# A change to a kernel

A Trainium2 kernel in raw Bass. Each change is traced through the code before it is run; then its result is given, and at the end why.

## The inputs

The reference program's inputs, by name, type and shape:

~~~text
x: float32 [3125, 64]
src: int32 [100000]
dst: int32 [100000]
edge_attr_16: float32 [100000, 16]
edge_attr_32: float32 [100000, 32]
edge_type_3: int32 [100000]
node_type_2: int32 [3125]
L0_gnn_W1: float32 [2, 64, 64]
L0_gnn_b1: float32 [2, 64]
L0_gnn_W2: float32 [2, 64, 64]
L0_gnn_b2: float32 [2, 64]
L0_gnn_W3: float32 [2, 64, 64]
L0_gnn_b3: float32 [2, 64]
L0_gnn_W4: float32 [2, 64, 64]
L0_gnn_b4: float32 [2, 64]
L0_gnn_W5: float32 [3, 16, 64]
L0_gnn_b5: float32 [3, 64]
L1_gnn_We: float32 [32, 64]
L1_gnn_be: float32 [64]
L1_gnn_Wm: float32 [64, 64]
L1_gnn_bm: float32 [64]
~~~

## The kernel

This version passes the check below. Parts that the changes do not touch are left out, as marked.

~~~python
import concourse.bass as bass
from concourse import mybir
from contextlib import ExitStack
N_NODES = 3125
N_EDGES = 100000
C = 64
F0, F1 = 16, 32
T_EDGE = 3
P = 128
NP = 125
NT = N_NODES // NP
CH = 512
TILES = CH // P
CHUNKS = 2 * -(-N_EDGES // (4 * CH))
HALF = CHUNKS * CH
EP = 2 * HALF
# ... lines 17 to 20 left out
DUMP = EP
# ... lines 22 to 24 left out
BOUNDS = (0, 6, 12, 18, 23, 25)
BATCH = 4
NT_DVE = 8
# ... lines 28 to 34 stand in the diff
PAIRS = EACH
SPLIT = 2
KT = (NT + SPLIT - 1) // SPLIT
KHALF = (KT + 1) // 2
PE_J = TILES - 1
PE_EDGES = 2 * P
PAIR_EDGES = 2 * PE_EDGES
RING1 = 4
SLOTS = 4
FEATS1 = 4
ROUND = float(2 ** 23)
MIDDLE = N_NODES // 2
PICK_LEAD = 3
PICK_RING = 6
PICKS = len(range(0, CHUNKS, 2))
UNITS = -(-PICKS // 2)
QUARTERS = (0, 7, 13, 19, NT)
def gnn_program(nc, t, out):
    f32, bf16, f16, i32 = mybir.dt.float32, mybir.dt.bfloat16, mybir.dt.float16, mybir.dt.int32
    ALU, ACT, AX = mybir.AluOpType, mybir.ActivationFunctionType, mybir.AxisListType
    ctx = ExitStack()
    with ctx:
# ... lines 57 to 60 left out
        def sem(name):
            return ctx.enter_context(nc.semaphore(name))
        def sems(name):
            return [sem(f"{name}_{s}") for s in range(2)]
        def scratch(name, shape, dt=f32):
            return nc.dram_tensor(name, shape, dt).ap()
        d_keep = scratch("d_keep", [1, EP], bf16)
        d_pen = scratch("d_pen", [1, EP], bf16)
# ... lines 69 to 75 stand in the diff
        d_x1 = scratch("d_x1", [N_NODES, C])
        d_run1 = scratch("d_run1", [EP + 1, 2 * C])
        d_before = scratch("d_before", [C * HALF, 1])
        d_own = scratch("d_own", [C * HALF, 1])
        ident = sb("ident", [P, P])
# ... lines 81 to 85 left out
        slot_i = sb("slot_i", [P, KT], i32)
        slot_of = sb("slot_of", [P, KT])
        pick_i = sb("pick_i", [P, NT], i32)
        pick_of = sb("pick_of", [NP, NT])
        sel = sb("sel", [P, 2, 3 * C])
        w_nodes = sb("w_nodes", [C + 1, 2, 4 * C])
# ... lines 92 to 96 left out
        xT = late[0:C + 1, :, :, :].rearrange("p i q c -> p (i q c)")[:, 0:N_NODES]
        typed = [sb(f"typed{k}", [P, 2, NT, C]) for k in range(2)]
        x_typed = [b[0:C + 1, :, :, :].rearrange("p a i c -> p (a i c)")[:, 0:N_NODES]
                   for b in typed]
        x_sb = sb("x_sb", [NP, NT, C])
        H_all = sb("H", [P, NT, 4 * C])
        H = H_all[0:NP, :, :]
        node_i = sb("node_i", [P, NT], i32)
# ... lines 105 to 107 left out
        row_i = sb("row_i", [P, NT], i32)
# ... lines 109 to 111 left out
        ntype_all = sb("ntype_i", [NP, N_NODES], i32)
        ntype_i = ntype_all[0:C + 1, :]
# ... lines 114 to 121 left out
        last_i = sb("last_i", [P, NT], i32)
        last1_i = sb("last1_i", [P, NT], i32)
# ... lines 124 to 126 left out
        first_i = sb("first_i", [P, NT], i32)
        mid_i = sb("mid_i", [NP, 2], i32)
        mid = sb("mid", [NP, 2])
        mid_mask = sb("mid_mask", [NP, NT])
# ... lines 131 to 146 left out
        idx = sb("idx", [P, CHUNKS, 2 * TILES], i32)
# ... lines 148 to 156 left out
        inj = [sb(f"inj{s}", [P, TILES, 2 * C]) for s in range(2)]
        keep_late = [sb(f"keep_late{s}", [P, CH], bf16) for s in range(2)]
        h3d = [sb(f"h3d{s}", [P, CH]) for s in range(2)]
        prod = [sb(f"prod{s}", [P, CH]) for s in range(2)]
        q2_sb = [sb(f"q2_sb{s}", [P, CH]) for s in range(2)]
        prob_wide = [sb(f"prob_wide{s}", [P, TILES, 2, C]) for s in range(2)]
        msg = [sb(f"msg{s}", [P, CH]) for s in range(2)]
        run = [sb(f"run{s}", [P, CH]) for s in range(2)]
        score, diff, expo, prob = ([sb(f"{n}{s}", [P, TILES, 2, 1]) for s in range(2)] for n in ("score", "diff", "expo", "prob"))
        top, total, inv = ([sb(f"{n}{s}", [P, TILES, 2]) for s in range(2)] for n in ("top", "total", "inv"))
        stage0 = [sb(f"stage0_{s}", [P, TILES, 2 * C]) for s in range(2)]
        before, y, down, mexp = h3d, q2_sb, msg, run
# ... lines 169 to 171 left out
            taken[0] += cols
            return block1[:, taken[0] - cols:taken[0]]
# ... lines 174 to 185 stand in the diff
        shift = prod[1][0:NP, 0:NP]
        slots, parts = ([zeros[:, :].bitcast(f16)[:, b * PAIR_EDGES:(b + 1) * PAIR_EDGES] for b in at]
                        for at in (range(SLOTS), range(SLOTS, SLOTS + 2)))
        hot = [b[0:NP, :].bitcast(bf16).rearrange("p (k e) -> p k e", k=KT) for b in (late_all, edge_lists)]
        table = [ntype_all[:, :].bitcast(bf16)[:, q * 2 * KT * C:(q + 1) * 2 * KT * C].rearrange("p (i c) -> p i c", c=C)
# ... lines 191 to 193 left out
        table0 = [part.rearrange("p (i c) -> p i c", c=2 * C)
                  for part in (both_parts[:, 0:NT * 2 * C], both_parts[:, NT * 2 * C:2 * NT * 2 * C], ntype_all[:, :].bitcast(bf16)[:, 0:NT * 2 * C])]
        left0 = typed[1][0:NP, :, :, :].rearrange("p a i c -> p (a i c)").rearrange("p (i c) -> p i c", c=2 * C)
        feat1 = feat + featm
        relu = relu + [prod[0][:, :]]
# ... lines 199 to 202 left out
        sq, centred = H[:, :, 2 * C:3 * C], H[:, :, 3 * C:4 * C]
# ... lines 204 to 208 left out
        got1 = H[:, :, 0:2 * C].rearrange("p i (q c) -> p i q c", q=2)
# ... lines 210 to 212 left out
        cross_all = prod[1][:, 0:2 * C]
        cross_sums = cross_all[0:NP, :].rearrange("p (q c) -> p q c", q=2)
        base = typed[1][0:NP, 0, :, :]
        wide = [pb(f"wide{s}", 2 * CH) for s in range(2)]
        bank = [pb(f"bank{b}", CH) for b in range(4)]
        q_sum = [wide[0][:, s * CH:(s + 1) * CH] for s in range(2)]
        p_pick = [wide[1][:, s * CH:(s + 1) * CH] for s in range(2)]
        p_inj, p_num, p_prob, p_out0 = bank
# ... lines 221 to 226 stand in the diff
        s_typed, s_proj, s_sel = sem("s_typed"), sem("s_proj"), sem("s_sel")
        s_h24, s_h3, s_rowlists, s_lists = sem("s_h24"), sem("s_h3"), sem("s_rowlists"), sem("s_lists")
        s_row_i, s_end, s_shift = sem("s_row_i"), sem("s_end"), sem("s_shift")
        s_first_i, s_last_i, s_injzero, s_inj = sem("s_first_i"), sem("s_last_i"), sem("s_injzero"), sem("s_inj")
        s_fix, s_fixed, s_mbcol, s_mbps, s_mb_i = sem("s_fix"), sem("s_fixed"), sem("s_mbcol"), sem("s_mbps"), sem("s_mb_i")
        s_vec, s_fix_row = sem("s_vec"), sem("s_fix_row")
        s_idx = sems("s_idx")
        got_rows = [sem(f"got_rows_{b}") for b in range(RING)]
# ... lines 235 to 242 left out
        s_cut, s_square, s_squared, s_var, s_sqrt, s_x1, s_x1_out = (sem("s_cut"), sem("s_square"), sem("s_squared"),
                                                                      sem("s_var"), sem("s_sqrt"), sem("s_x1"), sem("s_x1_out"))
        s_got = [sem(f"s_got_{g}") for g in range(GROUPS)]
        z_ready, relu_ready = sems("z_ready"), sems("relu_ready")
        first_ready, before_ready, y_ready, own_relu = sems("first_ready"), sems("before_ready"), sems("y_ready"), sems("own_relu")
        updown_ready, decay_ready, expm_ready = sems("updown_ready"), sems("decay_ready"), sems("expm_ready")
        mexp_ready, s_run, n_run, max_out = sems("mexp_ready"), sems("s_run"), sems("n_run"), sems("max_out")
# ... lines 250 to 256 stand in the diff
        s_mb, s_maxwide, s_maxps, s_dmx, s_wgt = (sem("s_mb"), sem("s_maxwide"),
                                                                  sem("s_maxps"), sem("s_dmx"), sem("s_wgt"))
        s_feats, s_fT, s_fTsb, s_y = sem("s_feats"), sem("s_fT"), sem("s_fTsb"), sem("s_y")
# ... lines 260 to 268 left out
        def batches(g):
            return [(g, n, a, min(a + BATCH, size(g))) for n, a in enumerate(range(0, size(g), BATCH))]
        batches_to = [sum(len(batches(k)) for k in range(g)) for g in range(GROUPS + 1)]
        def tiles_of(c):
            return PE_J if c % 2 == 0 else TILES
        def rows_of_stage0(b):
            return 16 * 2 * tiles_of(b) * len(range(b, CHUNKS, RING))
        copies0 = [len(range(s, UNITS, 2)) for s in range(2)]
        slots0 = [16 * len(range(b, UNITS, SLOTS)) for b in range(SLOTS)]
# ... lines 278 to 284 stand in the diff
        @block.sync
        def _(sp):
# ... lines 287 to 301 stand in the diff
                sp.dma_start(w5[b:b + T_EDGE * F0, b:b + C], t["W5"].rearrange("t f h -> (t f) h")).then_inc(s_weights, 16)
                sp.dma_start(w5[b + T_EDGE * F0:b + T_EDGE * (F0 + 1), b:b + C], t["b5"]).then_inc(s_weights, 16)
                sp.dma_start(we[b:b + F1, b:b + C], t["We"]).then_inc(s_weights, 16)
                sp.dma_start(we[b + F1:b + F1 + 1, b:b + C], t["be"]).then_inc(s_weights, 16)
            sp.dma_start(wm[0:C, :], t["Wm"]).then_inc(s_weights, 16)
# ... lines 307 to 318 stand in the diff
            sp.dma_start(d_run1[EP:EP + 1, C:2 * C], zeros[0:1, 0:C]).then_inc(s_lists, 16)
            of_node = d_h24.rearrange("(i p) c -> p i c", i=NT)
            sp.wait_ge(s_sel, NT)
            for a, b in ((0, WHOLE), (WHOLE, NP)):
                sp.dma_start(of_node[a:b], H[a:b, :, C:3 * C]).then_inc(s_h24, 16)
            def load_features0(s, r, of_edge):
                wait(sp, masked[s], r)
                for h in range(2):
                    sp.dma_start(types[s][h * C:(h + 1) * C, :],
                                 d_type[:, bass.ds(of_edge[h], CH)].to_broadcast([C, CH])).then_inc(feat_in[s], 16)
                    sp.dma_start(feat[s][h * C:h * C + T_EDGE * F0, :],
                                 t["ea16x3T"][:, bass.ds(of_edge[h], CH)]).then_inc(feat_in[s], 16)
            def load_keep(s, r, of_edge):
                wait(sp, keep_copied[s], r)
                wait(sp, h3_ready[s], r)
                for h in range(2):
                    sp.dma_start(keep[s][h * C:(h + 1) * C, :],
                                 d_keep[:, bass.ds(of_edge[h], CH)].to_broadcast([C, CH])).then_inc(keep_in[s], 16)
            def load_inj(s, r, of_inj):
                wait(sp, injT[s], r)
                sp.dma_start(inj[s][:, :, :], d_inj[bass.ds(of_inj, 2 * CH), :]
                             .rearrange("(p j h) c -> p j (h c)", j=TILES, h=2)).then_inc(inj_in[s], 16)
            def halves(c):
                return [c * CH, c * CH + HALF]
            sp.wait_ge(s_lists, 96)
# ... lines 344 to 361 stand in the diff
                    load_pick(c // 4 + SLOTS)
                load_features0(s, r, halves(c))
                load_inj(s, r, c * (2 * CH))
                load_keep(s, r, halves(c))
            def load_slots(u):
                if u >= SLOTS:
                    sp.wait_ge(hot_ready[u % 2], 2 * (UNITS + (u - SLOTS) // 2 + 1))
                sp.dma_start(slots[u % SLOTS], d_slot[2 * u:2 * u + 2, :].rearrange("(o a) e -> o (a e)", o=1)
                             .to_broadcast([P, PAIR_EDGES])).then_inc(slots_in[u % SLOTS], 16)
            def load_parts(u):
# ... lines 372 to 379 stand in the diff
                load_parts(u)
            for s in range(2):
                sp.wait_ge(stored[s], 16 * (CHUNKS // 2))
            sp.dma_start(cut0[:, :], d_run0[CUT_ROW:CUT_ROW + 1, :].to_broadcast([NP, C])).then_inc(s_cut, 16)
# ... lines 384 to 389 left out
            def load_pen(s, r, of_edge):
                sp.wait_ge(s_lists, 96)
                wait(sp, before_ready[s], r)
                for h in range(2):
                    sp.dma_start(keep[s][h * C:(h + 1) * C, :],
                                 d_pen[:, bass.ds(of_edge[h], CH)].to_broadcast([C, CH])).then_inc(keep_in[s], 16)
# ... lines 396 to 404 left out
            for c in range(CHUNKS):
                if c % 2 == 0 and c // 2 + SLOTS < PAIRS:
                    load_slots(c // 2 + SLOTS)
# ... lines 408 to 415 left out
            sp.dma_start(cut1[:, :, :], d_run1[CUT_ROW:CUT_ROW + 1, :].rearrange("a (q c) -> a q c", q=2).to_broadcast([NP, 2, C])).then_inc(s_cut, 16)
# ... lines 417 to 421 left out
        def _(pool):
            pool.iota(node_i[:, :], pattern=[[1, NT]], base=0, channel_multiplier=NT).then_inc(s_iota, 1)
# ... lines 424 to 429 stand in the diff
                pool.memset(feat[s][:, :], 1.0).then_inc(s_ones, 1)
            pool.memset(ones[:, :], 1.0).then_inc(s_ones, 1)
            pool.wait_ge(s_row_i, 1)
            for i in range(NT):
                pool.indirect_dma_start(out=found_all[:, i, :], out_offset=None, in_=t["dst"],
                                        in_offset=bass.IndirectOffsetOnAxis(ap=row_i[:, i:i + 1], axis=0)).then_inc(s_got[group_of(i)], 16)
            def gather0(c):
                if c in (0, RING):
                    pool.wait_ge(s_idx[c // RING], 16)
                if c == 2:
                    pool.wait_ge(s_end, 1)
                if c >= RING:
                    pool.wait_ge(q2_ready[c % 2], (c - RING) // 2 + 1)
                for h in range(2):
                    for j in range(tiles_of(c)):
                        at = h * TILES + j
                        pool.indirect_dma_start(out=ring[c % RING][:, j, h, :], out_offset=None, in_=d_h24,
                                                in_offset=bass.IndirectOffsetOnAxis(ap=idx[:, c, at:at + 1], axis=0)).then_inc(got_rows[c % RING], 16)
            def gather1(c):
                if c >= RING1:
                    pool.wait_ge(z_ready[c % 2], (c - RING1) // 2 + 1)
                for h in range(2):
                    for j in range(PE_J):
                        at = h * TILES + j
                        pool.indirect_dma_start(out=rows1[c % RING1][:, j, h, :], out_offset=None, in_=d_x1,
                                                in_offset=bass.IndirectOffsetOnAxis(ap=idx[:, c, at:at + 1], axis=0)).then_inc(got_rows[c % RING1], 16)
# ... lines 456 to 458 left out
            pool.wait_ge(s_injzero, 16 * ZEROS)
            pool.wait_ge(s_first_i, 1)
            for i in range(NT):
                pool.indirect_dma_start(out=d_inj, out_offset=bass.IndirectOffsetOnAxis(ap=first_i[:, i:i + 1], axis=0),
                                        in_=H_all[:, i, 3 * C:4 * C], in_offset=None).then_inc(s_inj, 16)
# ... lines 464 to 469 left out
            for i in range(NT):
                pool.indirect_dma_start(out=got0_all[:, i, :], out_offset=None, in_=d_run0,
                                        in_offset=bass.IndirectOffsetOnAxis(ap=last_i[:, i:i + 1], axis=0)).then_inc(s_got[group_of(i)], 16)
# ... lines 473 to 485 left out
            for i in range(NT):
                pool.indirect_dma_start(out=H_all[:, i, 0:2 * C], out_offset=None, in_=d_run1,
# ... lines 488 to 500 stand in the diff
                act.activation(sign[n % 2][:, :], keys[:, :], ACT.Sign, bias=node_half[:, i:i + 1],
                               accum_out=full_rows[:, i:i + 1]).then_inc(s_signs, 1)
            for i in range(NT):
                act.wait_ge(s_proj, i + 1)
                act.activation(H[:, i, C:3 * C], bank[i % 4][0:NP, 0:2 * C], ACT.Copy).then_inc(s_sel, 1)
            for i in range(NT):
                act.wait_ge(s_proj, NT + i + 1)
# ... lines 508 to 524 stand in the diff
                act.wait_ge(diff_ready[s], r + 1)
                act.activation(expo[s][:, :, :, :], diff[s][:, :, :, :], ACT.Exp).then_inc(exps_ready[s], 1)
            def widen(s, r, c):
                act.wait_ge(prob_ready[s], r + 1)
                wait(act, probT[s], r)
                act.activation(prob_wide[s][:, :, :, :], prob[s][:, :, :, :].to_broadcast([P, TILES, 2, C]),
                               ACT.Copy).then_inc(wide_ready[s], 1)
            def copy_keep(s, r, c):
                act.wait_ge(keep_in[s], 32 * (r + 1))
                wait(act, run_ready[s], r)
                act.activation(keep_late[s][:, :], keep[s][:, :], ACT.Copy).then_inc(keep_copied[s], 1)
            def copy_q2(s, r, c):
                act.wait_ge(q2_ready[s], r + 1)
                wait(act, msg_ready[s], r)
                act.activation(q2_sb[s][:, :], q_sum[s], ACT.Copy).then_inc(q2_copied[s], 1)
            def copy_picked(u):
                act.wait_ge(picked[1], u + 1)
                wait(act, q2_ready[0], 2 * (u - PICK_RING + 1))
                act.activation(picked_sb[u % PICK_RING][:, 0:columns_of(u)], p_pick[u % 2][:, 0:columns_of(u)], ACT.Copy).then_inc(own_ready[u % 2], 1)
            def store0(s, r, c):
                act.wait_ge(runT[s], r + 1)
                wait(act, stored[s], 16 * r)
                act.activation(stage0[s][:, :, :].rearrange("p j c -> p (j c)"), p_out0[:, :], ACT.Copy).then_inc(staged[s], 1)
                act.wait_ge(staged[s], r + 1)
                act.dma_start(d_run0[bass.ds(2 * CH * c, 2 * CH), :].rearrange("(p j h) c -> p j (h c)", j=TILES, h=2),
                              stage0[s][:, :, :]).then_inc(stored[s], 16)
# ... lines 551 to 571 left out
            act.activation(table[0][:, 0:NT, :], x1, ACT.Copy).then_inc(s_rounded, 1)
            act.wait_ge(s_left, 3)
            act.activation(table[1][:, 0:NT, :], across, ACT.Copy).then_inc(s_rounded, 1)
# ... lines 575 to 597 left out
            def store1(s, r, c):
                act.wait_ge(stored[s], 16 * (EACH + r))
                for q in range(2):
                    act.wait_ge(runT[s], EACH + 2 * r + q + 1)
                    act.activation(stage1[s][:, :, :, q, :], p_out1[:, q * CH:(q + 1) * CH].rearrange("p (j h c) -> p j h c", j=TILES, h=2),
                                   ACT.Copy).then_inc(staged[s], 1)
                act.wait_ge(staged[s], EACH + 2 * r + 2)
                act.dma_start(d_run1[bass.ds(2 * CH * c, 2 * CH), :].rearrange("(p j h) c -> p (j h c)", j=TILES, h=2),
# ... lines 606 to 616 left out
            for g in range(GROUPS):
                if g >= 2:
                    act.wait_ge(s_y, g - 1)
                for _, n, a, b in batches(g):
                    act.wait_ge(s_fT, batches_to[g] + n + 1)
                    act.activation(featsT[g % 2][n][0:C, 0:(b - a) * NP], bank[n][0:C, 0:(b - a) * NP], ACT.Copy).then_inc(s_fTsb, 1)
# ... lines 623 to 637 stand in the diff
                    ins = pe.matmul(bank[(NT + i) % 4][0:NP, 0:2 * C], x_typed[k][:, i:N_NODES:NT],
# ... lines 639 to 661 stand in the diff
                rows = [ring[c % RING][:, j, :, :].rearrange("p h c -> p (h c)") for j in range(TILES)]
                for j in range(tiles_of(c)):
                    ins = pe.matmul(q_sum[s][:, j:CH:TILES], rows[j][:, which:4 * C:2], ident[:, :], is_transpose=True,
                                    start=False, stop=True, skip_group_check=True)
                if c % 2 == 0:
                    for h in range(2):
                        at = c % 4 // 2 * PE_EDGES + h * P
                        ins = pe.matmul(q_sum[s][:, PE_J:CH:TILES], sel[:, which, (1 - h) * C:(3 - h) * C], picked_sb[c // 4 % PICK_RING][:, at:at + P],
                                        start=False, stop=True, skip_group_check=True)
                return ins
            def pick0(u, quarter):
                s, b, cols = u % 2, quarter // 2, columns_of(u)
# ... lines 674 to 676 left out
                for k in range(QUARTERS[quarter], QUARTERS[quarter + 1]):
                    for n in range(3):
                        ins = pe.matmul(p_pick[s][:, 0:cols], table0[n][:, k, :], hot0[b][:, k - b * KT, 0:cols],
# ... lines 680 to 682 left out
            def project0(s, r, c):
# ... lines 684 to 686 left out
                pe.wait_ge(got_rows[c % RING], 16 * 2 * tiles_of(c) * (c // RING + 1))
# ... lines 688 to 690 left out
            def turn_inj(s, r, c):
# ... lines 692 to 694 left out
                for j in range(TILES):
                    ins = pe.matmul(p_inj[:, j:CH:TILES], inj[s][:, j, :], ident[:, :], is_transpose=True,
# ... lines 697 to 700 left out
                add_rows(s, c, 0).then_inc(q2_ready[s], 1)
            def numerator(s, r, c):
# ... lines 703 to 710 stand in the diff
                ins.then_inc(num_ready[s], 1)
            def turn_prob(s, r, c):
# ... lines 713 to 715 left out
                for j in range(TILES):
                    ins = pe.matmul(p_prob[:, j:CH:TILES], prob_wide[s][:, j, :, :].rearrange("p h c -> p (h c)"), ident[:, :],
                                    is_transpose=True, start=True, stop=True)
                ins.then_inc(probT[s], 1)
            def turn_run(s, r, c):
# ... lines 721 to 728 stand in the diff
                ins.then_inc(runT[s], 1)
            pe.wait_ge(s_left, 2)
# ... lines 731 to 733 left out
            for c in range(-1, CHUNKS - 2):
                u, quarter = (c + 1) // 4 + PICK_LEAD, (c + 1) % 4
                if u < UNITS:
# ... lines 737 to 743 left out
            def project1(s, r, c):
# ... lines 745 to 748 left out
                pe.wait_ge(got_rows[c % RING1], rows_of_stage0(c % RING1) + 16 * 2 * PE_J * (c // RING1 + 1))
                for j in range(PE_J):
                    pe.matmul(p_m[c % 3][:, j:CH:TILES], rows1[c % RING1][:, j, :, :].rearrange("p h c -> p (h c)"), ident[:, :],
                              is_transpose=True, start=False, stop=True, skip_group_check=True)
# ... lines 753 to 759 left out
            def pick(u, half):
                s = u % 2
                pe.wait_ge(hot_ready[s], 2 * (UNITS + u // 2) + half + 1)
# ... lines 763 to 770 left out
            def turn1(s, r, c):
                for q, (src, ready) in enumerate(((run_s[s], s_run[s]), (run_n[s], n_run[s]))):
# ... lines 773 to 775 left out
                    for j in range(TILES):
                        ins = pe.matmul(p_out1[:, q * CH + j * P:q * CH + (j + 1) * P], src[:, j:CH:TILES], ident[:, :],
                                        is_transpose=True, start=True, stop=True)
# ... lines 779 to 813 left out
        def _(dve):
            linked = [0]
            def then(ins):
                linked[0] += 1
                ins.then_inc(s_vec, 1)
                dve.wait_ge(s_vec, linked[0])
            def nodes_of(ap):
                return ap.unsqueeze(2).to_broadcast([NP, ap.shape[1], C])
            def channels_of(ap, tiles=NT):
                return ap.unsqueeze(1).to_broadcast([NP, tiles, C])
            def edge_row(edge):
                then(dve.tensor_scalar(in_row[:, :], edge[:, :], float(HALF), float(1 - 2 * HALF), ALU.is_ge, ALU.mult))
                then(dve.scalar_tensor_tensor(tmp_n[:, :], edge[:, :], 2.0, in_row[:, :], ALU.mult, ALU.add))
            dve.memset(zeros[:, :], 0.0).then_inc(s_zeros, 1)
            dve.wait_ge(s_iota, 4)
# ... lines 829 to 857 stand in the diff
            dve.tensor_copy(type_r[:, :], type_i[:, :]).then_inc(s_rowlists, 1)
            then(dve.tensor_copy(mid[:, :], mid_i[:, :]))
            then(dve.tensor_tensor(mid_same[:, :], mid[:, 0:1], mid[:, 1:2], ALU.is_equal))
            then(dve.tensor_scalar(mid_mask[:, :], node[:, :], mid[:, 1:2], None, ALU.is_equal))
            then(dve.tensor_scalar(cross[:, :], node[:, :], mid[:, 1:2], mid_same[:, :], ALU.is_equal, ALU.mult))
            then(dve.tensor_scalar(not_cross[:, :], cross[:, :], -1.0, 1.0, ALU.mult, ALU.add))
# ... lines 864 to 885 stand in the diff
                                        accum_out=in_row[:, i:i + 1])
                if i % 4 == 3 or i == NT - 1:
                    then(ins)
            dve.scalar_tensor_tensor(end[:, :], full_rows[:, :], float(ROW), in_row[:, :], ALU.mult, ALU.add).then_inc(s_end, 1)
# ... lines 890 to 893 left out
            then(dve.tensor_scalar(last_row[:, :], tmp_n[:, :], float(-EP), None, ALU.add))
            then(dve.scalar_tensor_tensor(tmp_n[:, :], last[:, :], float(-HALF), cross[:, :], ALU.add, ALU.mult))
# ... lines 896 to 901 left out
            then(dve.tensor_tensor(tmp_n[:, :], tmp_n[:, :], has_edges[:, :], ALU.mult))
# ... lines 903 to 905 left out
            dve.tensor_copy(first_i[0:NP, :], tmp_n[:, :]).then_inc(s_first_i, 1)
            dve.wait_ge(s_h3, 1)
            dve.tensor_copy(fix[0:1, :], bank[0][0:1, 0:C]).then_inc(s_fix_row, 1)
            dve.wait_ge(s_mbps, 1)
            dve.tensor_scalar(cross_i[:, :], bank[2][:, 0:1], 2.0, 1.0, ALU.mult, ALU.add)
            dve.tensor_tensor(mb_i[:, :], bank[2][0:C, 0:1], lane[:, :], ALU.add).then_inc(s_mb_i, 1)
# ... lines 912 to 914 left out
            dve.tensor_scalar(last1_i[0:NP, :], last_row[:, :], float(EP), None, ALU.add).then_inc(s_last_i, 1)
# ... lines 916 to 927 left out
            dve.tensor_tensor(left0, H[:, :, C:3 * C], table0[0], ALU.subtract).then_inc(s_left, 1)
            dve.wait_ge(s_rounded, 2)
            dve.tensor_tensor(table0[2], left0, table0[1], ALU.subtract).then_inc(s_left, 1)
            def one_hot0(u, quarter):
                b, cols = quarter // 2, columns_of(u)
                if quarter == 0:
                    dve.wait_ge(slots_in[u % SLOTS], 16 * (u // SLOTS + 1))
# ... lines 935 to 939 left out
            def score_parts(s, r, c):
# ... lines 941 to 947 left out
                dve.tensor_tensor(diff[s][:, :, :, :], score[s][:, :, :, :], top[s][:, :, :].unsqueeze(3), ALU.subtract).then_inc(diff_ready[s], 1)
            def mask(s, r, c):
                dve.wait_ge(feat_in[s], 16 * 4 * (r + 1))
                wait(dve, q4_ready[s], r)
                dve.scalar_tensor_tensor(featm[s][:, :], types[s][:, :], type_of_row[:, :], feat[s][:, :],
                                         ALU.is_equal, ALU.mult).then_inc(masked[s], 1)
            def expand(s, r, c):
# ... lines 955 to 958 left out
                dve.tensor_tensor_scan(h3d[s][:, :], keep[s][:, :], p_inj[:, :], h3d[1 - s][:, CH - 1:CH],
                                       ALU.mult, ALU.add).then_inc(h3_ready[s], 1)
            def products(s, r, c):
# ... lines 962 to 964 left out
                dve.scalar_tensor_tensor(prod[s][:, :], h3d[s][:, :], 0.25, q_sum[s], ALU.mult, ALU.mult).then_inc(prod_ready[s], 1)
            def probabilities(s, r, c):
# ... lines 967 to 972 left out
                dve.tensor_tensor(prob[s][:, :, :, :], expo[s][:, :, :, :], inv[s][:, :, :].unsqueeze(3), ALU.mult).then_inc(prob_ready[s], 1)
            def message_sums(s, r, c):
                dve.wait_ge(probT[s], r + 1)
                dve.wait_ge(q2_copied[s], r + 1)
                dve.tensor_tensor(p_prob[:, :], p_prob[:, :], q2_sb[s][:, :], ALU.mult).then_inc(msg_ready[s], 1)
# ... lines 978 to 982 left out
                dve.tensor_tensor_scan(run[s][:, :], keep_late[s][:, :], p_prob[:, :], run[1 - s][:, CH - 1:CH],
                                       ALU.mult, ALU.add).then_inc(run_ready[s], 1)
# ... lines 985 to 999 left out
            def layer_norm(src, g, first):
# ... lines 1001 to 1003 left out
                dve.tensor_tensor(centred[:, at, :], src, nodes_of(mean[:, at]), ALU.subtract).then_inc(s_square, 1)
                dve.wait_ge(s_squared, first + g + 1)
                then(dve.tensor_reduce(var[:, at], sq[:, at, :], AX.X, ALU.add))
                dve.tensor_scalar(var[:, at], var[:, at], 1.0 / C, LN_EPS, ALU.mult, ALU.add).then_inc(s_var, 1)
# ... lines 1008 to 1016 left out
            def one_hot(u, half):
                s = u % 2
                if half == 0:
                    dve.wait_ge(slots_in[u % SLOTS], slots0[u % SLOTS] + 16 * (u // SLOTS + 1))
                    dve.wait_ge(picked[s], UNITS + u // 2)
                for k in range(half * KHALF, KT if half else KHALF):
                    ins = dve.tensor_scalar(hot[s][:, k, :], slots[u % SLOTS][0:NP, :], slot_of[0:NP, k:k + 1], None, ALU.is_equal)
                ins.then_inc(hot_ready[s], 1)
            def of_part(u):
                s = u % 2
                dve.wait_ge(parts_in[s], 16 * (u // 2 + 1))
                dve.wait_ge(picked[s], UNITS + u // 2 + 1)
                wait(dve, z_ready[1], u - 1)
                dve.scalar_tensor_tensor(own[s], parts[s], half_sum[:, 1:2], p_hot[s], ALU.is_equal, ALU.mult).then_inc(own_ready[s], 1)
            for q in range(3):
                then(dve.memset(table[q][:, NT:, :], 0.0))
            for u in range(2):
# ... lines 1034 to 1039 stand in the diff
            dve.tensor_tensor(acc[:, :, :], acc[:, :, :], across, ALU.add).then_inc(s_ones1, 1)
            dve.wait_ge(s_ones1, 1)
            for g in range(GROUPS):
# ... lines 1043 to 1048 left out
            dve.tensor_tensor(across, x1, table[0][:, 0:NT, :], ALU.subtract).then_inc(s_left, 1)
            dve.wait_ge(s_rounded, 4)
            dve.tensor_tensor(table[2][:, 0:NT, :], across, table[1][:, 0:NT, :], ALU.subtract).then_inc(s_left, 1)
            def maxima(s, r, c):
# ... lines 1053 to 1066 left out
                dve.tensor_tensor(y[s][:, :], p_m[c % 3][:, :], before[s][:, :], ALU.subtract).then_inc(y_ready[s], 1)
            def summands(s, r, c):
                dve.wait_ge(expm_ready[s], r + 1)
                dve.wait_ge(before_ready[s], r + 1)
                dve.scalar_tensor_tensor(mexp[s][:, :], p_m[c % 3][:, :], EPS, expm[s][:, :],
                                         ALU.add, ALU.mult).then_inc(mexp_ready[s], 1)
            def sums(s, r, c):
# ... lines 1074 to 1078 left out
                dve.tensor_tensor_scan(run_s[s][:, :], p_decay[:, :], expm[s][:, :], run_s[1 - s][:, CH - 1:CH],
                                       ALU.mult, ALU.add).then_inc(s_run[s], 1)
# ... lines 1081 to 1083 left out
                dve.tensor_tensor_scan(run_n[s][:, :], p_decay[:, :], mexp[s][:, :], run_n[1 - s][:, CH - 1:CH],
                                       ALU.mult, ALU.add).then_inc(n_run[s], 1)
# ... lines 1086 to 1100 left out
            dve.tensor_copy(max_ab_wide[:, :, :], max_ab[:, 0:2].unsqueeze(2).to_broadcast([C, 2, NP])).then_inc(s_maxwide, 1)
# ... lines 1102 to 1104 left out
            dve.tensor_tensor(dmx[:, :, :], mx[:, :, :], mm[:, :].unsqueeze(1).to_broadcast([NP, 2, C]), ALU.subtract).then_inc(s_dmx, 1)
# ... lines 1106 to 1177 left out
~~~

## The check

Each version is built for the chip and then run in the instruction-level simulator with its race detector on. The run must end, and the outputs must be finite and agree with the reference within bounds. A version can fail by a data race, a semaphore race, a deadlock, NaN or inf, wrong values, a read of memory that it has not written, or a refusal by the build. The simulator fills memory that was never written with NaN and refuses most reads of bytes that still belong to an earlier tile.

## Change 1, to the kernel above

~~~diff
--- before.py
+++ after.py
@@ -28,7 +28,8 @@
 RING = 8
 AHEAD = 6
 ZEROS = 28
-ZEROS_EARLY = 10
+ZEROS_EARLY = 8
+FIRST = 6 * NP
 WHOLE = NP // 16 * 16
 BIG = 1e30
 EACH = CHUNKS // 2
@@ -69,7 +70,7 @@
         d_type = scratch("d_type", [1, EP], bf16)
         d_slot = scratch("d_slot", [CHUNKS, PE_EDGES], f16)
         d_part = scratch("d_part", [CHUNKS, PE_EDGES], f16)
-        d_pick = scratch("d_pick", [PICKS, PE_EDGES], f16)
+        d_pick = scratch("d_pick", [4 * UNITS, PE_EDGES], f16)
         d_h24 = scratch("d_h24", [N_NODES, 2 * C])
         d_inj = scratch("d_inj", [EP + P * NT, C])
         d_run0 = scratch("d_run0", [EP + 1, C])
@@ -174,12 +175,11 @@
         expm, run_s, run_n = ([carve(CH) for s in range(2)] for _ in range(3))
         stage1 = [carve(TILES * 4 * C).rearrange("p (j h q c) -> p j h q c", j=TILES, h=2, q=2) for s in range(2)]
         relu = [carve(CH) for s in range(2)]
-        columns = stage0[0][:, :, :].rearrange("p j c -> p (j c)")[:, 0:4 * CHUNKS].rearrange("p (q h c) -> p q h c", q=2, h=2)
-        whole, rest = (stage0[1][:, :, :].rearrange("p j c -> p (j c)")[:, q * 2 * CHUNKS:(q + 1) * 2 * CHUNKS]
-                       .rearrange("p (h c) -> p h c", h=2) for q in range(2))
-        node_columns = prod[0][:, 0:2 * CHUNKS].rearrange("p (h c) -> p h c", h=2)
+        src_rows = [b[:, :].bitcast(i32)[0:CHUNKS, :].rearrange("c (p k) -> c p k", k=2 * TILES) for b in q2_sb]
+        pair_of = stage0[0][:, :, :].rearrange("p j c -> p (j c)")[0:CHUNKS, 0:PE_EDGES]
+        whole, rest = (stage0[1][:, :, :].rearrange("p j c -> p (j c)")[0:CHUNKS, q * PE_EDGES:(q + 1) * PE_EDGES] for q in range(2))
         slot_rows = msg[0][:, :].bitcast(f16)[0:CHUNKS, 0:2 * PE_EDGES]
-        pick_rows = msg[0][:, :].bitcast(f16)[0:PICKS, 2 * PE_EDGES:3 * PE_EDGES]
+        pick_rows = msg[0][:, :].bitcast(f16)[0:CHUNKS, 2 * PE_EDGES:3 * PE_EDGES]
         picked_all = typed[1][:, :, :, :].rearrange("p a i c -> p (a i c)")
         picked_sb = [picked_all[:, u * PAIR_EDGES:(u + 1) * PAIR_EDGES] for u in range(PICK_RING)]
         pick_slots = [msg[b // 2][:, :].bitcast(f16)[:, b % 2 * PAIR_EDGES:(b % 2 + 1) * PAIR_EDGES] for b in range(SLOTS)]
@@ -221,6 +221,7 @@
         p_m, p_decay, p_out1 = bank[0:3], bank[3], wide[0]
         p_hot = [wide[1][:, s * CH:(s + 1) * CH] for s in range(2)]
         s_const, s_nodes, s_edges = sem("s_const"), sem("s_nodes"), sem("s_edges")
+        s_w24, s_w31 = sem("s_w24"), sem("s_w31")
         s_wzero, s_weights, s_ones = sem("s_wzero"), sem("s_weights"), sem("s_ones")
         s_keys, s_iota, s_zeros = sem("s_keys"), sem("s_iota"), sem("s_zeros")
         s_half, s_signs = sem("s_half"), sem("s_signs")
@@ -250,7 +251,7 @@
         s_ones1 = sem("s_ones1")
         feat1_in = feat_in + inj_in
         feat1_base = [64 * EACH, 64 * EACH, 16 * EACH, 16 * EACH]
-        s_columns, s_columnsT, s_slot_rows, s_slots = sem("s_columns"), sem("s_columnsT"), sem("s_slot_rows"), sem("s_slots")
+        s_slot_rows, s_slots = sem("s_slot_rows"), sem("s_slots")
         s_rounded, s_left = sem("s_rounded"), sem("s_left")
         slots_in, parts_in = [sem(f"slots_in_{b}") for b in range(SLOTS)], sems("parts_in")
         hot_ready, picked, own_ready = sems("hot_ready"), sems("picked"), sems("own_ready")
@@ -278,7 +279,10 @@
         def columns_of(u):
             return min(2, PICKS - 2 * u) * PE_EDGES
         def rows_of_unit(u):
-            return d_pick[2 * u:min(2 * u + 2, PICKS), :].rearrange("(o a) e -> o (a e)", o=1).to_broadcast([P, columns_of(u)])
+            n = columns_of(u) // PE_EDGES
+            return d_pick.rearrange("(u a b) e -> b u a e", a=2, b=2)[0, u:u + 1, 0:n, :].to_broadcast([P, n, PE_EDGES])
+        def slots_of_unit(u):
+            return pick_slots[u % SLOTS][:, 0:columns_of(u)].rearrange("p (a e) -> p a e", e=PE_EDGES)
         def wait(eng, semaphore, count):
             if count > 0:
                 eng.wait_ge(semaphore, count)
@@ -287,15 +291,21 @@
             sp.dma_start(keys[:, :], t["keys"].to_broadcast([NP, ROWS])).then_inc(s_keys, 16)
             sp.dma_start(xT[0:C], t["xT"]).then_inc(s_nodes, 16)
             sp.dma_start(ntype_i[:, :], t["node_type"].to_broadcast([C + 1, N_NODES])).then_inc(s_nodes, 16)
+            for name, a, b in (("3", 3 * C, 4 * C), ("1", 0, C)):
+                sp.dma_start(w_nodes[0:C, :, a:b], t["W" + name].rearrange("t f h -> f t h")).then_inc(s_w31, 16)
+                sp.dma_start(w_nodes[C:C + 1, :, a:b], t["b" + name].rearrange("(a t) h -> a t h", a=1)).then_inc(s_w31, 16)
+            all_idx = t["src"].rearrange("(c p) k -> p c k", p=P)
             sp.dma_start(dst_i[:, :], t["dst"].rearrange("a b -> (a b)").rearrange("(p k) -> p k", p=P)).then_inc(s_edges, 16)
             sp.dma_start(prev_i[:, :], t["dst_prev"]).then_inc(s_edges, 16)
             sp.dma_start(type_i[:, :], t["etype"]).then_inc(s_edges, 16)
-            all_idx = t["src"].rearrange("(c p) k -> p c k", p=P)
-            sp.dma_start(idx[:, 0:RING, :], all_idx[:, 0:RING, :]).then_inc(s_idx[0], 16)
+            sp.dma_start(mid_i[:, :], t["mid"].to_broadcast([NP, 2])).then_inc(s_edges, 16)
+            of_chunk = t["src"].rearrange("(c p) k -> c p k", p=P)
+            for b in range(2):
+                sp.dma_start(src_rows[b], of_chunk[:, b * C:(b + 1) * C, :]).then_inc(s_const, 16)
             sp.dma_start(ident[:, :], t["ident"]).then_inc(s_const, 16)
             sp.dma_start(half_sum[:, :], t["half_sum"]).then_inc(s_const, 16)
             sp.dma_start(type_of_row[:, :], t["type_of_row"]).then_inc(s_const, 16)
-            sp.dma_start(x_sb[:, :, :], t["x"].rearrange("(p i) c -> p i c", i=NT)).then_inc(s_const, 16)
+            sp.dma_start(idx[:, 0:RING, :], all_idx[:, 0:RING, :]).then_inc(s_idx[0], 16)
             sp.wait_ge(s_wzero, 2)
             for h in range(2):
                 b = h * C
@@ -307,12 +317,17 @@
             sp.dma_start(wm[C:C + 1, :], t["bm"]).then_inc(s_weights, 16)
             flat = d_inj[0:EP, :].rearrange("(z p r) c -> z p (r c)", z=ZEROS, p=P)
             sp.wait_ge(s_zeros, 1)
-            sp.wait_ge(s_nodes, 16 * 8)
+            sp.wait_ge(s_nodes, 32)
+            sp.wait_ge(s_w24, 32)
             for z in range(ZEROS_EARLY):
                 sp.dma_start(flat[z], zeros[:, :]).then_inc(s_injzero, 16)
             sp.wait_ge(s_rowlists, 3)
             for dst, src in ((d_keep, keep_r), (d_pen, pen_r), (d_type, type_r)):
                 sp.dma_start(dst.rearrange("a (p b) -> (a p) b", p=P), src[:, :]).then_inc(s_lists, 16)
+            sp.wait_ge(s_slot_rows, 4)
+            sp.dma_start(d_pick[0:CHUNKS, :], pick_rows).then_inc(s_slots, 16)
+            for n, rows in enumerate((d_slot, d_part)):
+                sp.dma_start(rows, slot_rows[:, n * PE_EDGES:(n + 1) * PE_EDGES]).then_inc(s_slots, 16)
             sp.wait_ge(s_ones, 3)
             sp.dma_start(d_run0[EP:EP + 1, :], zeros[0:1, 0:C]).then_inc(s_lists, 16)
             sp.dma_start(d_run1[EP:EP + 1, 0:C], ones[0:1, 0:C]).then_inc(s_lists, 16)
@@ -344,18 +359,24 @@
             for c in range(2):
                 load_features0(c, 0, halves(c))
                 load_keep(c, 0, halves(c))
+            sp.wait_ge(s_slots, 48)
+            for u in range(SLOTS):
+                sp.dma_start(slots_of_unit(u), rows_of_unit(u)).then_inc(slots_in[u], 16)
             sp.wait_ge(s_h24, 32)
             for z in range(ZEROS_EARLY, ZEROS):
                 sp.dma_start(flat[z], zeros[:, :]).then_inc(s_injzero, 16)
+            sp.wait_ge(s_injzero, 16 * ZEROS)
+            sp.dma_start(idx[:, RING:CHUNKS, :], all_idx[:, RING:CHUNKS, :]).then_inc(s_idx[1], 16)
             def load_pick(u):
                 sp.wait_ge(hot_ready[1], 2 * (u - SLOTS + 1))
-                sp.dma_start(pick_slots[u % SLOTS][:, 0:columns_of(u)], rows_of_unit(u)).then_inc(slots_in[u % SLOTS], 16)
+                sp.dma_start(slots_of_unit(u), rows_of_unit(u)).then_inc(slots_in[u % SLOTS], 16)
             sp.wait_ge(s_fix_row, 1)
             sp.wait_ge(s_inj, 16 * NT)
             sp.dma_start(d_inj[1:2, :], fix[0:1, :]).then_inc(s_fixed, 16)
             sp.wait_ge(s_fixed, 16)
             for c in range(2):
                 load_inj(c, 0, c * (2 * CH))
+            sp.dma_start(x_sb[:, :, :], t["x"].rearrange("(p i) c -> p i c", i=NT)).then_inc(s_fixed, 16)
             for c in range(2, CHUNKS):
                 s, r = c % 2, c // 2
                 if c % 4 == 2 and c // 4 + SLOTS < UNITS:
@@ -372,8 +393,6 @@
                 sp.wait_ge(own_ready[u % 2], copies0[u % 2] + u // 2)
                 sp.dma_start(parts[u % 2], d_part[2 * u:2 * u + 2, :].rearrange("(o a) e -> o (a e)", o=1)
                              .to_broadcast([P, PAIR_EDGES])).then_inc(parts_in[u % 2], 16)
-            sp.wait_ge(s_slots, 48)
-            sp.wait_ge(s_injzero, 16 * ZEROS)
             for u in range(SLOTS):
                 load_slots(u)
             for u in range(2):
@@ -424,6 +443,9 @@
             pool.iota(lane_i[:, :], pattern=[[0, 1]], base=0, channel_multiplier=HALF).then_inc(s_iota, 1)
             pool.iota(slot_i[:, :], pattern=[[1, KT]], base=0, channel_multiplier=KT).then_inc(s_iota, 1)
             pool.iota(pick_i[:, :], pattern=[[NP, NT]], base=0, channel_multiplier=1).then_inc(s_iota, 1)
+            pool.wait_ge(s_iota, 4)
+            pool.memset(xT[C:C + 1], 1.0).then_inc(s_iota, 1)
+            pool.wait_ge(s_iota, 5)
             pool.memset(w5[:, :], 0.0).then_inc(s_wzero, 1)
             pool.memset(we[:, :], 0.0).then_inc(s_wzero, 1)
             for s in range(2):
@@ -488,13 +510,10 @@
                                         in_offset=bass.IndirectOffsetOnAxis(ap=last1_i[:, i:i + 1], axis=0)).then_inc(s_got[group_of(i)], 16)
         @block.scalar
         def _(act):
-            for name, a, b in (("24", C, 3 * C), ("3", 3 * C, 4 * C), ("1", 0, C)):
-                act.dma_start(w_nodes[0:C, :, a:b], t["W" + name].rearrange("t f h -> f t h")).then_inc(s_nodes, 16)
-                act.dma_start(w_nodes[C:C + 1, :, a:b], t["b" + name].rearrange("(a t) h -> a t h", a=1)).then_inc(s_nodes, 16)
-            act.dma_start(mid_i[:, :], t["mid"].to_broadcast([NP, 2])).then_inc(s_keys, 16)
-            act.dma_start(idx[:, RING:CHUNKS, :], t["src"].rearrange("(c p) k -> p c k", p=P)[:, RING:CHUNKS, :]).then_inc(s_idx[1], 16)
+            act.dma_start(w_nodes[0:C, :, C:3 * C], t["W24"].rearrange("t f h -> f t h")).then_inc(s_w24, 16)
+            act.dma_start(w_nodes[C:C + 1, :, C:3 * C], t["b24"].rearrange("(a t) h -> a t h", a=1)).then_inc(s_w24, 16)
             act.wait_ge(s_half, 1)
-            act.wait_ge(s_keys, 32)
+            act.wait_ge(s_keys, 16)
             for n, i in enumerate(range(NT_DVE, NT)):
                 if n >= 2:
                     act.wait_ge(s_signs, n - 1)
@@ -508,17 +527,7 @@
                 act.activation(H[:, i, :].rearrange("p (q c) -> p q c", q=4)[:, 0::3, :],
                                bank[(NT + i) % 4][0:NP, 0:2 * C].rearrange("p (q c) -> p q c", q=2), ACT.Copy).then_inc(s_sel, 1)
             act.wait_ge(s_sel, 2 * NT)
-            act.wait_ge(s_columnsT, 1)
-            act.activation(slot_rows, bank[3][0:CHUNKS, 0:2 * PE_EDGES], ACT.Copy).then_inc(s_slot_rows, 1)
-            act.activation(pick_rows, bank[1][0:PICKS, 0:PE_EDGES], ACT.Copy).then_inc(s_slot_rows, 1)
-            act.wait_ge(s_slot_rows, 2)
-            act.dma_start(d_pick, pick_rows).then_inc(s_slots, 16)
-            for n, rows in enumerate((d_slot, d_part)):
-                act.dma_start(rows, slot_rows[:, n * PE_EDGES:(n + 1) * PE_EDGES]).then_inc(s_slots, 16)
             act.activation(table0[0], H[:, :, C:3 * C], ACT.Copy).then_inc(s_rounded, 1)
-            act.wait_ge(s_slots, 48)
-            for u in range(SLOTS):
-                act.dma_start(pick_slots[u][:, :], rows_of_unit(u)).then_inc(slots_in[u], 16)
             act.wait_ge(s_left, 1)
             act.activation(table0[1], left0, ACT.Copy).then_inc(s_rounded, 1)
             def exponents(s, r, c):
@@ -623,15 +632,17 @@
                 square_and_root(g, GROUPS)
         @block.tensor
         def _(pe):
-            pe.wait_ge(s_nodes, 16 * 8)
-            pe.wait_ge(s_typed, 2)
+            pe.wait_ge(s_w24, 32)
             for i in range(NT):
+                if i * NP in (0, FIRST):
+                    pe.wait_ge(s_typed, 4 if i else 2)
                 if i >= 4:
                     pe.wait_ge(s_sel, i - 3)
                 for k in range(2):
                     ins = pe.matmul(bank[i % 4][0:NP, 0:2 * C], x_typed[k][:, i * NP:(i + 1) * NP], w_nodes[:, k, C:3 * C],
                                     start=(k == 0), stop=(k == 1))
                 ins.then_inc(s_proj, 1)
+            pe.wait_ge(s_w31, 64)
             for i in range(NT):
                 pe.wait_ge(s_sel, NT + i - 3)
                 for k in range(2):
@@ -639,23 +650,15 @@
                                     w_nodes[:, k, :].rearrange("p (q c) -> p q c", q=4)[:, 0::3, :], start=(k == 0), stop=(k == 1))
                 ins.then_inc(s_proj, 1)
             pe.wait_ge(s_sel, 2 * NT)
-            pe.wait_ge(s_const, 16 * 4)
-            pe.wait_ge(s_columns, 1)
-            for n in range(4):
-                pe.matmul(bank[3][0:CHUNKS, n * P:(n + 1) * P], columns[:, n // 2, n % 2, :], ident[:, :], is_transpose=True,
-                          start=True, stop=True)
-            for h in range(2):
-                ins = pe.matmul(bank[1][0:PICKS, h * P:(h + 1) * P], node_columns[:, h, 0:CHUNKS:2], ident[:, :], is_transpose=True,
-                                start=True, stop=True)
-            ins.then_inc(s_columnsT, 1)
-            for i in range(NT):
-                ins = pe.matmul(bank[0][0:1, 0:C], mid_mask[:, i:i + 1], H[:, i, 3 * C:4 * C], start=(i == 0), stop=(i == NT - 1))
-            ins.then_inc(s_h3, 1)
+            pe.wait_ge(s_const, 16 * 5)
             pe.wait_ge(s_end, 1)
             pe.matmul(wide[0][0:NP, 0:1], shift, end[:, NT - 1:NT], start=True, stop=True).then_inc(s_shift, 1)
             pe.wait_ge(s_ones, 3)
             pe.wait_ge(s_mbcol, 1)
             pe.matmul(bank[2][:, 0:1], ones[:, :], mb_col[:, :], start=True, stop=True).then_inc(s_mbps, 1)
+            for i in range(NT):
+                ins = pe.matmul(bank[0][0:1, 0:C], mid_mask[:, i:i + 1], H[:, i, 3 * C:4 * C], start=(i == 0), stop=(i == NT - 1))
+            ins.then_inc(s_h3, 1)
             pe.wait_ge(s_weights, 16 * 10)
             pe.wait_ge(s_mb_i, 1)
             def add_rows(s, c, which):
@@ -703,8 +706,6 @@
                 pe.wait_ge(prod_ready[s], r + 1)
                 if c > 0:
                     pe.wait_ge(score_ready[1 - s], r + s)
-                else:
-                    pe.wait_ge(s_slot_rows, 2)
                 for j in range(TILES):
                     ins = pe.matmul(p_num[:, j * P:(j + 1) * P], prod[s][:, j:CH:TILES], ident[:, :], is_transpose=True,
                                     start=True, stop=True)
@@ -721,8 +722,6 @@
                 pe.wait_ge(run_ready[s], r + 1)
                 if c > 0:
                     pe.wait_ge(staged[1 - s], r + s)
-                else:
-                    pe.wait_ge(s_slot_rows, 1)
                 for j in range(TILES):
                     ins = pe.matmul(p_out0[:, j * P:(j + 1) * P], run[s][:, j:CH:TILES], ident[:, :], is_transpose=True,
                                     start=True, stop=True)
@@ -829,29 +828,31 @@
             dve.tensor_copy(lane[:, :], lane_i[:, :])
             then(dve.tensor_copy(node[:, :], node_i[0:NP, :]))
             dve.tensor_scalar(node_half[:, :], node[:, :], -1.0, -0.5, ALU.mult, ALU.add).then_inc(s_half, 1)
-            then(dve.memset(xT[C:C + 1], 1.0))
-            then(dve.memset(H_all[96:P, :, 3 * C:4 * C], 0.0))
-            then(dve.memset(row_i[:, :], 0))
-            then(dve.memset(last_i[:, :], 0))
-            then(dve.memset(last1_i[:, :], 0))
-            then(dve.tensor_scalar(first_i[:, :], node_i[:, :], float(DUMP), None, ALU.add))
-            dve.wait_ge(s_nodes, 16 * 8)
-            w24 = w_nodes[:, :, C:3 * C].rearrange("p t (c n) -> p t c n", n=2)
-            then(dve.tensor_tensor(w24[:, :, :, 0], w24[:, :, :, 0], w24[:, :, :, 1], ALU.subtract))
-            for k in range(2):
-                dve.scalar_tensor_tensor(x_typed[k], ntype_i[:, :], float(k), xT, ALU.is_equal, ALU.mult).then_inc(s_typed, 1)
-            dve.wait_ge(s_keys, 32)
+            dve.wait_ge(s_keys, 16)
             for i in range(NT_DVE):
                 ins = dve.tensor_scalar(le[i % 4][:, :], keys[:, :], node[:, i:i + 1], 0.0, ALU.is_le, ALU.add,
                                         accum_out=full_rows[:, i:i + 1])
                 if i % 4 == 3:
                     then(ins)
+            then(dve.memset(row_i[:, :], 0))
+            then(dve.memset(H_all[96:P, :, 3 * C:4 * C], 0.0))
+            dve.wait_ge(s_nodes, 32)
+            dve.wait_ge(s_iota, 5)
+            dve.wait_ge(s_w24, 32)
+            w24 = w_nodes[:, :, C:3 * C].rearrange("p t (c n) -> p t c n", n=2)
+            then(dve.tensor_tensor(w24[:, :, :, 0], w24[:, :, :, 0], w24[:, :, :, 1], ALU.subtract))
+            for a, b in ((0, FIRST), (FIRST, N_NODES)):
+                for k in range(2):
+                    dve.scalar_tensor_tensor(x_typed[k][:, a:b], ntype_i[:, a:b], float(k), xT[:, a:b], ALU.is_equal, ALU.mult).then_inc(s_typed, 1)
             then(dve.memset(mb_col[:, :], 0.0))
             dve.wait_ge(s_signs, NT - NT_DVE)
             then(dve.tensor_scalar(full_rows[:, NT_DVE:NT], full_rows[:, NT_DVE:NT], -0.5, ROWS / 2, ALU.mult, ALU.add))
             dve.tensor_copy(row_i[0:NP, :], full_rows[:, :]).then_inc(s_row_i, 1)
             then(dve.memset(start[:, :], 0.0))
-            dve.wait_ge(s_edges, 48)
+            then(dve.memset(last_i[:, :], 0))
+            then(dve.memset(last1_i[:, :], 0))
+            then(dve.tensor_scalar(first_i[:, :], node_i[:, :], float(DUMP), None, ALU.add))
+            dve.wait_ge(s_edges, 64)
             dve.tensor_tensor(keep_r[:, :], dst_i[:, :], prev_i[:, :], ALU.is_equal).then_inc(s_rowlists, 1)
             then(dve.tensor_tensor(dst_step[:, :], prev_i[:, :], dst_i[:, :], ALU.subtract))
             dve.tensor_scalar(pen_r[:, :], dst_step[:, :], BIG, None, ALU.mult).then_inc(s_rowlists, 1)
@@ -864,22 +865,24 @@
             def rounded(ap):
                 then(dve.tensor_scalar(ap, ap, ROUND, None, ALU.add))
                 then(dve.tensor_scalar(ap, ap, -ROUND, None, ALU.add))
-            dve.wait_ge(s_const, 16 * 4)
+            dve.wait_ge(s_const, 16 * 5)
+            edge = [b[:, :, PE_J:2 * TILES:TILES].rearrange("c p h -> c h p") for b in src_rows]
+            def part(ap, b):
+                return ap.rearrange("c (h p) -> c h p", h=2)[:, :, b * C:(b + 1) * C]
+            for b in range(2):
+                dve.tensor_scalar(part(pick_rows, b), edge[b], float(-MIDDLE), None, ALU.add).then_inc(s_slot_rows, 1)
+                then(dve.tensor_scalar(part(whole, b), edge[b], 1.0 / NT, -0.5 + 0.5 / NT, ALU.mult, ALU.add))
+            rounded(whole)
+            for b in range(2):
+                then(dve.scalar_tensor_tensor(part(rest, b), part(whole, b), float(-NT), edge[b], ALU.mult, ALU.add))
+            then(dve.tensor_scalar(pair_of, rest, 0.5, -0.25, ALU.mult, ALU.add))
+            rounded(pair_of)
+            dve.scalar_tensor_tensor(slot_rows[:, 0:PE_EDGES], whole, float(KT), pair_of, ALU.mult, ALU.add).then_inc(s_slot_rows, 1)
+            dve.scalar_tensor_tensor(slot_rows[:, PE_EDGES:2 * PE_EDGES], pair_of, -2.0, rest, ALU.mult, ALU.add).then_inc(s_slot_rows, 1)
+            then(dve.tensor_scalar(pick_of[:, :], pick_i[0:NP, :], float(-MIDDLE), None, ALU.add))
             then(dve.memset(prod[1][:, 0:P], 0.0))
             then(dve.tensor_copy(shift[:, 1:NP], ident[0:NP, 0:NP - 1]))
-            dve.tensor_copy(slot_of[:, :], slot_i[:, :])
-            for n in range(2):
-                dve.wait_ge(s_idx[n], 16)
-            edge = idx[:, :, PE_J:2 * TILES:TILES].rearrange("p c h -> p h c")
-            then(dve.tensor_scalar(node_columns, edge, float(-MIDDLE), None, ALU.add))
-            then(dve.tensor_scalar(pick_of[:, :], pick_i[0:NP, :], float(-MIDDLE), None, ALU.add))
-            then(dve.tensor_scalar(whole, edge, 1.0 / NT, -0.5 + 0.5 / NT, ALU.mult, ALU.add))
-            rounded(whole)
-            then(dve.scalar_tensor_tensor(rest, whole, float(-NT), edge, ALU.mult, ALU.add))
-            then(dve.tensor_scalar(columns[:, 1], rest, 0.5, -0.25, ALU.mult, ALU.add))
-            rounded(columns[:, 1])
-            then(dve.scalar_tensor_tensor(columns[:, 0], whole, float(KT), columns[:, 1], ALU.mult, ALU.add))
-            dve.scalar_tensor_tensor(columns[:, 1], columns[:, 1], -2.0, rest, ALU.mult, ALU.add).then_inc(s_columns, 1)
+            then(dve.tensor_copy(slot_of[:, :], slot_i[:, :]))
             for i in range(NT):
                 dve.wait_ge(s_got[group_of(i)], 16 * size(group_of(i)))
                 ins = dve.tensor_scalar(le[i % 4][:, 0:ROW], found[:, i, :], node[:, i:i + 1], 0.0, ALU.is_le, ALU.add,
@@ -1034,6 +1037,7 @@
                 for half in range(2):
                     one_hot(u, half)
             dve.wait_ge(s_sel, 2 * NT)
+            dve.wait_ge(s_fixed, 32)
             then(dve.tensor_tensor(acc[:, :, :], x_sb[:, :, :], H[:, :, 0:C], ALU.add))
             dve.wait_ge(s_cut, 16)
             then(dve.tensor_tensor(across, channels_of(cut0[:, :]), nodes_of(cross[:, :]), ALU.mult))
~~~

### Trace

1. Hunks in order.
 - Constants: ZEROS_EARLY 10→8, new FIRST = 750.
 - d_pick grows from [49,256] to [100,256].
 - The views columns/node_columns become src_rows (on q2_sb), pair_of (stage0[0]), whole/rest (stage0[1]) and a 98-row pick_rows (msg[0]).
 - Semaphores: s_w24 and s_w31 are added; s_columns and s_columnsT are removed.
 - rows_of_unit is rewritten and slots_of_unit is added.
 - SP: takes W3/W1, mid_i, the src_rows loads, the three slot stores, the first pick loads and late idx; x_sb moves to s_fixed.
 - Pool: memset of xT row 64, with s_iota reaching 5.
 - ACT: loses those DMAs and the two PSUM copies.
 - PE: split s_typed wait, no column transposes, s_h3 matmuls moved later, two c = 0 waits dropped.
 - DVE: reordered prologue, slot arithmetic in row layout, a wait on s_fixed 32.

2. Semaphore totals. s_nodes: xT and ntype, 32. s_w24: two ACT DMAs, 32. s_w31: two names by two DMAs, 64. s_edges: dst, prev, type, mid, 64. s_const: two src_rows, ident, half_sum, type_of_row, 80 = `16 * 5`. s_keys: 16. Every printed wait equals its total. s_fixed reaches 16 from the d_inj row; SP waits for 16 before issuing x_sb, so the 32 on DVE needs both. s_slot_rows: two pick_rows parts plus two slot_rows halves give 4, all from DVE.

3. d_pick indexing. CHUNKS = 98, PICKS = 49, UNITS = 25. `"(u a b) e -> b u a e"` at b = 0 gives rows 4u + 2a. u = 0: rows 0 and 2; u = 12: 48 and 50; u = 24: n = min(2, 1) = 1, row 96. Are rows 98 and 99, which nobody writes, ever read? Row 98 would need u = 24, a = 1, and `0:n` excludes it. The store `d_pick[0:CHUNKS, :]` covers 0..97, and `sp.wait_ge(s_slots, 48)` stands before the first load.

4. Slot arithmetic. src_rows[b] is [98, 64, 8], loaded from tile rows 64b..64b+63. `PE_J:2 * TILES:TILES` selects k = 3 and 7, the two halves; edge[b] is [98, 2, 64]. part(ap, b) is [98, 2, 64] inside column h·128 + p. The removed transposes also wrote column h·128 + p (those of node_columns for the even chunks only), so the column layout agrees. Magnitudes in f16: node − 1562 stays within ±1562; whole·13 + pair is at most 124·13 + 12 = 1624. All are below 2048 in magnitude, where f16 holds integers exactly. All operands start at partition 0.

5. Read-after-write on DVE. whole is written under `then` for both b, rounded(whole) uses `then`, rest uses `then`, and pair_of likewise. The last two slot_rows ops read only completed values and write disjoint halves. Each dependent read has a semaphore wait, as the Trainium skill requires for this engine.

6. msg[0] reuse. slot_rows and pick_rows occupy f16 columns 0..767 of msg[0]; pick_slots[0] and [1] occupy 0..1023. Could a load overwrite rows being stored? The loads follow `sp.wait_ge(s_slots, 48)`, the full count of all three stores, and the stores follow s_slot_rows 4. Ordered.

7. q2_sb reuse. Could ACT's first copy_q2 overwrite src_rows under a DVE read? copy_q2 waits q2_ready, from PE work after `pe.wait_ge(s_end, 1)`; DVE increments s_end after the `then` that follows the last edge read. Ordered. q2_sb is its own `sb` allocation; whether a left-out view also covers it is not printed.

8. xT row. The memset on Pool covers partition 64; the DMA covers 0..63, so they are disjoint. Pool waits for s_iota 4 first, hence the fifth increment is unambiguous. DVE waits s_iota 5 and s_nodes 32 before reading xT. Closed.

9. Split x_typed. The first two increments cover columns 0..749 for k = 0 and 1; tiles 0..5 read up to 749. At i = 6, `i * NP` is 750 and the wait becomes 4. The second loop strides all columns after 4. W24 is complete before DVE's subtract and PE's first matmul; W3/W1 columns are awaited through s_w31 64. The DVE subtract touches only C:3C, disjoint in bytes from the W3/W1 loads.

10. Dropped PE waits. p_num is bank[1] and p_out0 is bank[3]. The guarded readers were the ACT copies out of those banks, now gone. The remaining earlier readers are projection copies, covered by `pe.wait_ge(s_sel, 2 * NT)`. bank[0] for s_h3 is covered by the same wait. mid_mask, formerly ordered through s_columns, is now ordered by s_end, which DVE issues later than the mid_mask `then`.

11. Could the later s_h3 deadlock? PE now needs s_mbcol before it. DVE waits s_h3, then s_mbps, with only the fix copy printed between. s_mbps needs s_mbcol, so if DVE increments it, that must occur before the s_h3 wait; the incrementing line itself is left out. The old order would have needed the same placement.

12. ACT's `table0[0]` write loses its wait on s_columnsT. It keeps `act.wait_ge(s_sel, 2 * NT)`. Does both_parts overlap anything DVE uses between x_typed and the old s_columns point? The definition is left out. Its size is 2·25·128 bf16 = 12800 B, the size of typed[0], whose PE readers end at s_sel 2·NT; this fits but is not proved.

13. SP's queue for deadlock. Before s_slot_rows 4, DVE needs s_signs, s_edges, s_const and s_w24; every such SP DMA is issued before SP's first wait, and ACT's sign loop needs only s_half and s_keys. s_wzero comes from Pool after its own iotas. Late idx is issued after s_injzero, before s_fix_row; Pool needs s_idx[1] only at c = 8, which also waits on q2_ready. No cycle appears in the printed lines.

14. zeros reuse. load_slots overwrites zeros. The zero fill and the d_run rows finish first: `sp.wait_ge(s_injzero, 16 * ZEROS)` and `sp.wait_ge(s_lists, 96)` both stand earlier on SP. The removed copies of these waits are therefore covered.

15. Memsets moved. row_i, last_i, last1_i and first_i are each set under `then` before their partial overwrite. H_all[96:128] is cleared before s_typed rises, and ACT writes that H region only after PE's second loop. x_sb's printed reader waits s_fixed 32.

16. Weighing. No fault follows from the printed lines. The riskiest new access is the DMA of src into q2_sb and its reuse by copy_q2, closed by `pe.wait_ge(s_end, 1)`; the residual doubt is the unseen both_parts alias. The forecast is a pass.

Verdict before the run: it passes the check (chance of passing: 83 in 100).

### Result

The version passed the check. It also gave the right result on a Trainium2 chip.

## Why change 1 passed

A near version failed with a data race:

~~~text
RaceCondition: Serialization hazard (Pool instruction with Q7 core 4 writing SBUF partitions 64-79 then Pool instruction with Q7 core 0 writing SBUF partitions 64-79): the earlier instruction is Pool instruction #9 and engine Pool is only synchronized with Pool instructions through #4 when the current instruction issues; two Q7 cores both reading, or both writing, the same 16 SBUF partitions at the same time can corrupt data and hang the Pool engine (seen on trn2 hardware). Make the Pool engine wait for the earlier instruction's completion before it issues the current one.
Earlier instruction:
[cut]
~~~

From that version to this one:

~~~diff
--- before.py
+++ after.py
@@ -444,5 +444,7 @@
             pool.iota(slot_i[:, :], pattern=[[1, KT]], base=0, channel_multiplier=KT).then_inc(s_iota, 1)
             pool.iota(pick_i[:, :], pattern=[[NP, NT]], base=0, channel_multiplier=1).then_inc(s_iota, 1)
+            pool.wait_ge(s_iota, 4)
             pool.memset(xT[C:C + 1], 1.0).then_inc(s_iota, 1)
+            pool.wait_ge(s_iota, 5)
             pool.memset(w5[:, :], 0.0).then_inc(s_wzero, 1)
             pool.memset(we[:, :], 0.0).then_inc(s_wzero, 1)
~~~

The easiest place to break is Pool's new `pool.memset(xT[C:C + 1], 1.0)`. Its operand starts at partition 64, so Q7 cores are counted from there and core 0 writes partitions 64-79. The `node_i`, `slot_i` and `pick_i` iotas before it and `pool.memset(w5[:, :], 0.0)` after it start at partition 0, so there core 4 serves partitions 64-79. By the message, two Q7 cores writing the same 16 partitions at once can corrupt data and hang Pool. The Trainium skill adds that consecutive Pool instructions are no barrier between cores.

`pool.wait_ge(s_iota, 4)` counts the four iotas (`node_i`, `lane_i`, `slot_i`, `pick_i`) as complete before the memset issues. `pool.wait_ge(s_iota, 5)` counts the memset before `w5` is cleared.

The near version lacks exactly these two waits. Its message reports core 4, then core 0, both on 64-79: a partition-0 instruction followed by the memset, likely the `pick_i` iota and the `xT` memset, since the pair's names are cut. That is the first wait's case. The reverse order, which the second wait covers, is not run alone.

The old code had no such overlap here, because DVE set that row with `then(dve.memset(xT[C:C + 1], 1.0))`.

The trace in hindsight. The pass was reached without its central reason. Step 8 touched the right lines but read `pool.wait_ge(s_iota, 4)` as making "the fifth increment" "unambiguous". It never raised the Q7 overlap on partitions 64-79 and did not mention Pool's own wait for 5. Step 16 then ranked the `q2_sb` reuse as riskiest; the near version shows that the Pool memset was at least as exposed.

Step 13 is false in "ACT's sign loop needs only s_half and s_keys": the loop also has `act.wait_ge(s_signs, n - 1)`, which ACT's own increments meet, so no cycle follows.

Step 14 misnames a removed wait: the diff takes `sp.wait_ge(s_slots, 48)` and `sp.wait_ge(s_injzero, 16 * ZEROS)` away before `load_slots`, and no wait on s_lists. The earlier `sp.wait_ge(s_slots, 48)` covers the first, so its conclusion stands. Step 15 is loose in "only after PE's second loop": ACT writes that H region tile by tile during that loop, from `act.wait_ge(s_proj, NT + i + 1)` on, which is still after the memset.

The counts in steps 2, 3, 4 and 12 recompute correctly. Steps 7, 11 and 12 leaned on left-out lines; the pass shows no fault there in the simulator, and the chip result was right.

To carry over. When a memset moves to Pool with a start partition such as 64, map the Q7 cores from that start and compare them with the Pool instructions before and after it. Where different cores write the same 16 partitions, look for a Pool wait on the earlier instruction's completion on each side.
